# A change to a kernel

A Trainium2 kernel in raw Bass. Each change is traced through the code before it is run; then its result is given, and at the end why.

## The inputs

From the reference program:

~~~python
kernel_name = 'mk_seq_postln_d1_jaxref_r8_b17c87'
_drawn_inputs = setup_inputs
def setup_inputs(seed: int=0):
    np.random.seed(seed)
    _w = jnp.asarray
    def _L0_attn_setup():
        import jax, jax.numpy as jnp
        import numpy as np
        B, N, D = (8, 128, 512)
        H = 8
        HEAD_DIM = D // H
        E = HEAD_DIM // H
        key = jax.random.key(seed)
        ks = jax.random.split(key, 7)
        s = 0.02
        return {'x': jax.random.normal(ks[0], (B, N, D), dtype=jnp.float32), 'Wqk_w': jax.random.normal(ks[1], (2 * HEAD_DIM, D), dtype=jnp.float32) * s, 'Wqk_b': jnp.zeros((2 * HEAD_DIM,), dtype=jnp.float32), 'Wv_w': jax.random.normal(ks[2], (HEAD_DIM, D), dtype=jnp.float32) * s, 'Wv_b': jnp.zeros((HEAD_DIM,), dtype=jnp.float32), 'Wo_w': jax.random.normal(ks[3], (D, HEAD_DIM), dtype=jnp.float32) * s, 'Wo_b': jnp.zeros((D,), dtype=jnp.float32)}
    _L0_attn_in = _L0_attn_setup()
    def _L0_ffn_setup():
        import jax, jax.numpy as jnp
        import numpy as np
        H = 512
        I = 1792
        G = 128
        def dequant(q, s, g=G):
            O, In = q.shape
            return (q.reshape(O, In // g, g).astype(s.dtype) * s[:, :, None]).reshape(O, In)
        key = jax.random.key(seed)
        ks = jax.random.split(key, 7)
        x = jax.random.normal(ks[0], (2, 256, H), dtype=jnp.float32)
        def mk_qlinear(kq, ksc, out_d, in_d):
            q = jax.random.randint(kq, (out_d, in_d), -8, 8, dtype=jnp.int32)
            s = jax.random.uniform(ksc, (out_d, in_d // G), dtype=jnp.float32, minval=0.005, maxval=0.02)
            return (q, s)
        gate_q, gate_s = mk_qlinear(ks[1], ks[2], I, H)
        up_q, up_s = mk_qlinear(ks[3], ks[4], I, H)
        down_q, down_s = mk_qlinear(ks[5], ks[6], H, I)
        return {'x': x, 'gate_q': gate_q, 'gate_s': gate_s, 'up_q': up_q, 'up_s': up_s, 'down_q': down_q, 'down_s': down_s}
    _L0_ffn_in = _L0_ffn_setup()
    _d = {'L0_attn_x': _L0_attn_in['x'], 'L0_attn_Wqk_w': _L0_attn_in['Wqk_w'], 'L0_attn_Wqk_b': _L0_attn_in['Wqk_b'], 'L0_attn_Wv_w': _L0_attn_in['Wv_w'], 'L0_attn_Wv_b': _L0_attn_in['Wv_b'], 'L0_attn_Wo_w': _L0_attn_in['Wo_w'], 'L0_attn_Wo_b': _L0_attn_in['Wo_b'], 'L0_ffn_gate_q': _L0_ffn_in['gate_q'], 'L0_ffn_gate_s': _L0_ffn_in['gate_s'], 'L0_ffn_up_q': _L0_ffn_in['up_q'], 'L0_ffn_up_s': _L0_ffn_in['up_s'], 'L0_ffn_down_q': _L0_ffn_in['down_q'], 'L0_ffn_down_s': _L0_ffn_in['down_s']}
    _x0 = _d['L0_attn_x']
    _d['L0_attn_x'] = jax.random.normal(jax.random.fold_in(jax.random.key(seed), 1), (2, 1024, 512), dtype=_x0.dtype)
    del _x0
    return _d
def setup_inputs(seed=0):
    import zlib
    import numpy as np
    out = dict(_drawn_inputs(seed))
    spreads = {'L0_attn_Wqk_b': (0.0, 0.8), 'L0_attn_Wv_b': (0.0, 0.8), 'L0_attn_Wo_b': (0.0, 0.1)}
    factors = {'L0_attn_Wqk_w': 8.0, 'L0_attn_Wv_w': 8.0, 'L0_attn_Wo_w': 8.0}
    for name, (base, spread) in spreads.items():
        noise = np.random.default_rng([zlib.crc32(name.encode()), seed]).standard_normal(out[name].shape)
        drawn = base * np.exp(spread * noise) if base else spread * noise
        out[name] = jnp.asarray(drawn.astype(out[name].dtype))
    for name, factor in factors.items():
        out[name] = (out[name] * factor).astype(out[name].dtype)
    return out
~~~

## The kernel

This version passes the check below. Parts that the changes do not touch are left out, as marked.

~~~python
from contextlib import ExitStack
import numpy as np
import concourse.bass as bass
from concourse import mybir
ALU = mybir.AluOpType
ACT = mybir.ActivationFunctionType
F32 = mybir.dt.float32
F16 = mybir.dt.float16
I32 = mybir.dt.int32
AX = mybir.AxisListType
P = 128
B, N, D = 2, 1024, 512
T = B * N
H, E = 8, 8
HD = H * E
I = 1792
C = D // P
G = I // P
TB = 512
# ... lines 20 to 26 stand in the diff
PARTS = 4 * (1 + N // TB)
VC = 32
HG = 4
NG = H // HG
STEPS = NG * KT
# ... lines 32 to 38 stand in the diff
HELD = 4
# ... lines 40 to 46 stand in the diff
            return ctx.enter_context(nc.sbuf_tensor(name, shape, dt))
        def sem(name):
            return ctx.enter_context(nc.semaphore(name))
        stack = [sb(f"stack{b}", [P, 2 * TH * N], F16) for b in range(B)]
        qs = [stack[b][:, 0:TH * N].rearrange("p (k t n) -> p k t n", k=N // TB, t=TH) for b in range(B)]
        ks = [stack[b][:, TH * N:].rearrange("p (t n) -> p t n", t=TH) for b in range(B)]
# ... lines 53 to 61 left out
        gamma = sb("gamma", [P, B], F32)
        arena = sb("arena", [P, NB, C * TB], F32)
        xt = [arena[:, k, :].rearrange("p (c n) -> p c n", c=C) for k in range(2)]
        vst = [arena[:, 2 + b, :].rearrange("p (k h v) -> p k h v", k=KT, h=H) for b in range(B)]
        x1t = [arena[:, k, :].bitcast(F16).rearrange("p (t m n) -> p t m n", t=BT, n=P) for k in range(NB)]
        x1v = [arena[:, k, :].bitcast(F16).rearrange("p (t s c n) -> p s c t n", t=BT, s=2, c=C) for k in range(NB)]
        x1 = sb("x1", [P, T // P, D], F32)
# ... lines 69 to 71 left out
        wg = sb("wg", [P, C, I], F16)
        wu = sb("wu", [P, C, I], F16)
        pbuf = sb("pbuf", [P, 4, 2 * TB], F32)
        sg = [pbuf[:, 0, k * TB:(k + 1) * TB] for k in range(2)]
        wob = sb("wob", [P, BT, D], F32)
# ... lines 77 to 83 stand in the diff
        gs_s, us_s = [scales[:, k * G * C:(k + 1) * G * C].rearrange("p (g c) -> p g c", g=G) for k in range(2)]
        ds_s = scales[:, 2 * G * C:].rearrange("p (c g) -> p c g", c=C)
        small = sb("small", [P, 3 * G * C], F32)
        ratio = sb("ratio", [P, 3 * G * C], F32)
        gr, ur = [ratio[:, k * G * C:(k + 1) * G * C].rearrange("p (g c) -> p g c", g=G) for k in range(2)]
        dr = ratio[:, 2 * G * C:].rearrange("p (c g) -> p c g", c=C)
        ident = sb("ident", [P, P], F32)
        mhalf = sb("mhalf", [P, BT], F32)
# ... lines 92 to 99 stand in the diff
        mres = sb("mres", [P, HG * BT], F32)
        mp = sb("mp", [P, 2, 3 * HG * BT], F16)
        mrows = sb("mrows", [3 * HG * BT, 2, P], F16)
        ident16 = sb("ident16", [P, P], F16)
# ... lines 104 to 107 left out
        ps = ctx.enter_context(nc.psum_tensor("ps", [P, 8, TB], F32))
        bank = [ps[:, k, :] for k in range(8)]
        AVB = 6
        VTB = (3, AVB)
        gbank, ubank = (bank[4], bank[7]), (bank[5], bank[6])
        RING = (4, 5, 7)
        s_xt = [[sem(f"xt_loaded{k}_{c}") for c in range(C)] for k in range(2)]
        s_wqk = sem("qk_weights_loaded")
# ... lines 116 to 121 stand in the diff
        s_dq = sem("down_q_loaded")
        s_id = sem("identity_ready")
        s_fill = sem("stack1_filled")
        s_pick = sem("pick_columns_ready")
        s_zero = sem("v_zeroed")
# ... lines 127 to 140 left out
        s_low = sem("qk_low_ready")
        s_put = sem("rows_placed_in_psum")
# ... lines 143 to 149 stand in the diff
        s_mld = [sem(f"max_rows_in_stack{g}") for g in range(NG)]
        s_scf = sem("scores_full")
        s_exp = sem("exp_done")
        s_av = sem("av_step_done")
        s_ave = sem("av_evacuated")
        s_rec = sem("denominators_inverted")
        s_add = sem("attention_added")
# ... lines 157 to 163 left out
        s_x1t = [sem(f"x1t_turned{u}") for u in range(NB)]
# ... lines 165 to 174 left out
        s_tf = sem("results_turned")
        s_tr = sem("results_added")
# ... lines 177 to 221 stand in the diff
            return slice(part, part + 3, 2) if kind == 0 else slice(2 * part, 2 * part + 2)
        def place_rows(engine, jj):
            for kind in range(2):
                for part in range(2):
                    for slot in range(4)[half_slots(kind, part)]:
                        r, at = ROWS * jj + E * slot, kind * HD + jj * HD // 2
                        src = (high, low)[part][at:at + HD // 2, :]
                        if kind:
                            engine.dma_start(ks[1][r:r + E, :, :], src).then_inc(s_stk1[jj], 16)
# ... lines 231 to 234 left out
        def first_unit(n):
            u, r = divmod(n, H * BT * 2)
            g, r = divmod(r, FG)
            tt, r = divmod(r, BT * 4)
            qt, r = divmod(r, 4)
            half, jj = divmod(r, 2)
# ... lines 241 to 249 stand in the diff
                    blk = t // G - 1
                    turns[blk] = p
                    slots[p] = [[], [("turn", blk, 0)], [("turn", blk, 1)], [("turn", blk, 2), ("turn", blk, 3)]]
                elif t < TILES and t + LAG <= p:
# ... lines 254 to 258 left out
        slots, turns = slots_of_periods()
# ... lines 260 to 265 left out
        def _(sp):
            def load_xt(b):
                for k in range(2):
                    if b == 0 and k == 0:
                        sp.dma_start(wqk_s[:], wqkT).then_inc(s_wqk, 16)
                    for c in range(C):
                        q0 = (2 * b + k) * TB
                        sp.dma_start(xt[k][:, c, :], xT[c, :, q0:q0 + TB]).then_inc(s_xt[k][c], 16)
                    if b == 0 and k == 0:
                        sp.dma_start(bqk_s[:], bqk).then_inc(s_bqk, 16)
            load_xt(0)
            sp.dma_start(wv_s[:], wvT).then_inc(s_wv, 16)
            sp.dma_start(bv_s[:], bv).then_inc(s_wv, 16)
# ... lines 279 to 288 stand in the diff
                    sp.dma_start(qs[b][r:r + 3, k, 2 * g:2 * g + 2, :],
                                 mrows[6 * BT * jj:6 * BT * (jj + 1), f % 2, :]).then_inc(s_mld[g], 16)
            max_rows(0)
            sp.dma_start(gs_s[:], gs).then_inc(s_sc, 16)
            sp.dma_start(us_s[:], us).then_inc(s_sc, 16)
            sp.dma_start(ds_s[:], ds).then_inc(s_sc, 16)
            sp.dma_start(x1[:, 0:8, :], x[0:8].rearrange("t p n -> p t n")).then_inc(s_x[0], 16)
            sp.wait_ge(s_low, 3)
# ... lines 297 to 313 stand in the diff
                max_rows(f)
                if f == 5:
                    turn_x1(0)
            for u in range(1, NB):
                turn_x1(u)
            for blk in range(NB - 1):
                sp.wait_ge(s_res, BT * (blk + 1))
                sp.dma_start(out[blk * BT:(blk + 1) * BT].rearrange("t p n -> p t n"),
                             x1[:, blk * BT:(blk + 1) * BT, :]).then_inc(s_out, 16)
            for t in range(T // P - BT, T // P):
                sp.wait_ge(s_res, t + 1)
                sp.dma_start(out[t], x1[:, t, :]).then_inc(s_out, 16)
            sp.wait_ge(s_out, 16 * (NB - 1 + BT))
        @block.gpsimd
        def _(pool):
# ... lines 329 to 389 left out
            def x1_parts(u, t):
# ... lines 391 to 394 left out
                nc.gpsimd.tensor_copy(split[:, t, 0, :], x1[:, n, :]).then_inc(s_hi, 1)
# ... lines 396 to 398 left out
            def apply(n, done, tiles=range(BT)):
                pool.wait_ge(s_rstd, n + 1)
                for t in tiles:
                    x1_t = x1[:, (n % NB) * BT + t, :]
                    nc.gpsimd.tensor_scalar(x1_t, x1_t, mv[:, t, 0:1], rstd[:, t:t + 1], ALU.subtract, ALU.mult)\
# ... lines 404 to 415 stand in the diff
                        add_attention(u, t)
                if f == 4:
# ... lines 418 to 447 left out
        def _(act):
# ... lines 449 to 462 left out
            def high_parts(b):
# ... lines 464 to 466 left out
                for k in range(2):
                    cols = slice(k * TB, (k + 1) * TB)
                    if b:
# ... lines 470 to 472 left out
                        nc.scalar.activation(high[:, cols], qkf[:, cols], ACT.Copy).then_inc(s_high, 1)
# ... lines 474 to 476 left out
            def keep(n):
                kind, k, t = placed[n]
                act.wait_ge(s_put, n + 1)
                if kind:
                    nc.scalar.activation(ks[0][:, t, k * TB:(k + 1) * TB], bank[PUT[n % 3]], ACT.Identity,
# ... lines 482 to 516 stand in the diff
                    wo_out(u, k)
                if kind == "M":
                    max_out(u)
# ... lines 520 to 526 left out
                keep(n)
            project_v(0)
# ... lines 529 to 546 stand in the diff
                  .then_inc(s_gs[t % 2], 1)
            def silu(t):
# ... lines 549 to 553 left out
            def down_out(t, c):
                blk, i = divmod(t, G)
                act.wait_ge(s_df[c], t + 1)
                if i < G - 1:
                    dst, scl = bank[c], dr[:, c, i:i + 1]
                else:
                    dst, scl = y[:, blk % 2, c, :], ds_s[:, c, i:i + 1]
                    if blk >= 2:
                        act.wait_ge(s_tf, BT * (blk - 1))
# ... lines 563 to 570 stand in the diff
                if p < TILES:
                    scale_gate(p, 0)
# ... lines 573 to 583 left out
        def _(pe):
            def projections(b):
                def qk(k, c):
# ... lines 587 to 590 left out
                    mm = nc.tensor.matmul(bank[k], wqk_s[:, c, :], xt[k][:, c, :], start=(c == 0), stop=(c == C - 1))
                    if c == C - 1:
                        mm.then_inc(s_proj, 1)
                def v(c):
                    for k in range(2):
                        mm = nc.tensor.matmul(bank[2][k * HD:(k + 1) * HD, :], wv_s[:, c, :], xt[k][:, c, :],
# ... lines 597 to 621 left out
            def put(n):
                kind, k, t = placed[n]
# ... lines 624 to 629 left out
                for part in range(2):
                    mm = nc.tensor.matmul(bank[PUT[n % 3]], pick[:, kind, part, t, :],
                                          (high, low)[part][:, k * TB:(k + 1) * TB], start=(part == 0), stop=(part == 1))
                mm.then_inc(s_put, 1)
            def first_pass(n):
                u, g, tt, qt, half, jj = first_unit(n)
                b, k = divmod(u, N // TB)
                t = 2 * g + tt
                if b == 0 and qt == 0 and jj == 0:
                    pe.wait_ge(s_kept, 3 * t + 2 + half if k == 0 else 3 * TH + t + 1)
                elif n == 2 * H * BT * 2:
# ... lines 641 to 677 stand in the diff
                b, k = divmod(u, N // TB)
# ... lines 679 to 686 stand in the diff
                    pe.wait_ge(s_projr, 6)
# ... lines 688 to 697 stand in the diff
                pe.wait_ge(s_exp, 2 * n + 2)
                if n == 0:
# ... lines 700 to 709 stand in the diff
            pe.wait_ge(s_still, 1)
            for _ in range(10):
                nc.tensor.matmul(bank[7], still[:, 0:P], still[:], start=True, stop=True)
# ... lines 713 to 724 left out
            for n, use in enumerate(before):
                ring_use(*use)
# ... lines 727 to 743 stand in the diff
                    pe.wait_ge(s_gs[t % 2], C * (t // 2) + c)
                for a in range(2):
                    mm = nc.tensor.matmul(gbank[t % 2], wg[:, c, i * P:(i + 1) * P], x1v[blk][:, a, c, :, :],
                                          start=(c == 0 and a == 0), stop=(a == 1), skip_group_check=True)
                mm.then_inc(s_gf[t % 2], 1)
            def up(t, c):
                blk, i = divmod(t, G)
                if t >= 2 or c:
                    pe.wait_ge(s_us[t % 2], C * (t // 2) + c)
                elif t == 1:
                    pe.wait_ge(s_ave, NB * NG)
                for a in range(2):
                    mm = nc.tensor.matmul(ubank[t % 2], wu[:, c, i * P:(i + 1) * P], x1v[blk][:, a, c, :, :],
                                          start=(c == 0 and a == 0), stop=(a == 1), skip_group_check=True)
                mm.then_inc(s_uf[t % 2], 1)
            def down(t, c):
                blk, i = divmod(t, G)
                if c == 0:
# ... lines 762 to 768 stand in the diff
                    pe.wait_ge(s_tr, BT * (blk - 1) + c + 1)
                for a in range(2):
# ... lines 771 to 777 stand in the diff
                    mm = nc.tensor.transpose(bank[k][:, c * P:(c + 1) * P], y[:, blk % 2, c, k * P:(k + 1) * P],
                                             ident[:])
# ... lines 780 to 793 stand in the diff
                for k, (group, c) in enumerate(((gate, 0), (up, 0), (gate, 1), (up, 1))):
                    if p < TILES:
# ... lines 796 to 798 left out
                    slot(p, k)
        @block.vector
# ... lines 801 to 810 stand in the diff
                for k in range(2):
                    dve.wait_ge(s_projr, 3 * b + k + 1)
                    nc.vector.tensor_reduce(tops[:, k:k + 1], qkf[:, k * TB:(k + 1) * TB], AX.X, ALU.max,
# ... lines 814 to 816 left out
            def scale_row(b):
                dve.wait_ge(s_turned, b + 1)
                src = bank[3][0:1, 0:P].rearrange("p (a n) -> p a n", a=2)
                nc.vector.tensor_reduce(row[:, 0:2], src, AX.X, ALU.max).then_inc(s_row, 1)
# ... lines 821 to 829 left out
            def place_scales(b):
# ... lines 831 to 834 left out
                nc.vector.tensor_copy(gamma[:, b:b + 1], bank[3][:, P + 2:P + 3]).then_inc(s_unit, 1)
            def low_parts():
                dve.wait_ge(s_unit, 3)
                for k in range(2):
                    cols = slice(k * TB, (k + 1) * TB)
                    dve.wait_ge(s_high, k + 1)
                    nc.vector.scalar_tensor_tensor(out=low[:, cols], in0=qkf[:, cols], scalar=unit[:, 0:1],
                                                   in1=high[:, cols], op0=ALU.mult, op1=ALU.subtract).then_inc(s_low, 1)
            def place_v(b):
                dve.wait_ge(s_vt, b + 1)
                for k in range(2):
                    src = bank[VTB[b]].rearrange("p (t k h e) -> p t k h e", t=BT, k=2, h=H)[:, :, k, :, :]
                    nc.vector.tensor_copy(vst[b][:, k * BT:(k + 1) * BT, :, 0:E], src).then_inc(s_vc, 1)
# ... lines 848 to 871 stand in the diff
            def mean_variance(n):
                dve.wait_ge(s_bn, BT * (n + 1))
                if n > NB:
                    dve.wait_ge(s_res, BT * (n - NB))
# ... lines 876 to 886 left out
            def scale_ratios():
# ... lines 888 to 890 left out
                nc.vector.tensor_scalar(small[:], small[:], TINY * TINY / 4, TINY, ALU.is_lt, ALU.mult).then_inc(s_raw, 1)
                dve.wait_ge(s_raw, 2)
                nc.vector.tensor_tensor(scales[:], small[:], scales[:], ALU.add).then_inc(s_raw, 1)
# ... lines 894 to 896 left out
                for first, last, n in ((0, 2 * G * C, C), (2 * G * C, 3 * G * C, G)):
                    own, after, to = [tile[:, first:last].rearrange("p (a n) -> p a n", n=n)
                                      for tile in (scales, small, ratio)]
                    nc.vector.tensor_tensor(to[:, :, 0:n - 1], own[:, :, 0:n - 1], after[:, :, 1:n], ALU.mult)\
                      .then_inc(s_ratio, 1)
            row_maxima(0)
# ... lines 903 to 917 stand in the diff
                    row_maxima(1)
                if n == 38:
                    scale_row(1)
# ... lines 921 to 928 stand in the diff
                    for k in range(2):
# ... lines 930 to 936 stand in the diff
                if t == 0 and c == 0:
                    dve.wait_ge(s_ratio, 2)
                nc.vector.tensor_scalar(ubank[t % 2], ubank[t % 2], ur[:, t % G, c:c + 1], None, ALU.mult)\
                  .then_inc(s_us[t % 2], 1)
            def product(t):
                dve.wait_ge(s_uf[t % 2], C * (t // 2 + 1))
                dve.wait_ge(s_gs[t % 2], C * (t // 2 + 1))
                nc.vector.scalar_tensor_tensor(out=sg[t % 2], in0=ubank[t % 2], scalar=us_s[:, t % G, C - 1:C],
                                               in1=sg[t % 2], op0=ALU.mult, op1=ALU.mult).then_inc(s_us[t % 2], 1)
            def down_out(t, c):
                blk, i = divmod(t, G)
                dve.wait_ge(s_df[c], t + 1)
                if i < G - 1:
                    dst, scl = bank[c], dr[:, c, i:i + 1]
                else:
                    dst, scl = y[:, blk % 2, c, :], ds_s[:, c, i:i + 1]
                    if blk >= 2:
                        dve.wait_ge(s_tf, BT * (blk - 1))
                nc.vector.tensor_scalar(dst, bank[c], scl, None, ALU.mult).then_inc(s_dr[c], 1)
            def add_result(blk, k):
                n = BT * blk + k
                dve.wait_ge(s_tf, n + 1)
                nc.vector.tensor_tensor(x1[:, n, :], bank[k], x1[:, n, :], ALU.add).then_inc(s_tr, 1)
            def result_stats(blk, k):
                n = BT * blk + k
                dve.wait_ge(s_tr, n + 1)
# ... lines 963 to 970 stand in the diff
                        add_result(*args)
            for p in range(PERIODS):
# ... lines 973 to 1005 left out
            for k in range(BT):
                x1_t = x1[:, (NB - 1) * BT + k, :]
                dve.wait_ge(s_rstd, 2 * NB + k)
                nc.vector.tensor_scalar(x1_t, x1_t, mv[:, k, 0:1], rstd[:, k:k + 1], ALU.subtract, ALU.mult)\
                  .then_inc(s_res, 1)
def kernel(L0_attn_x, L0_attn_Wqk_w, L0_attn_Wqk_b, L0_attn_Wv_w, L0_attn_Wv_b, L0_attn_Wo_w, L0_attn_Wo_b,
# ... lines 1012 to 1014 left out
    x = np.asarray(L0_attn_x).reshape(T, D)
    wqk, bqk = np.asarray(L0_attn_Wqk_w), np.asarray(L0_attn_Wqk_b)
# ... lines 1017 to 1025 stand in the diff
        "wqkT": wqk.T.reshape(C, P, 2 * HD).transpose(1, 0, 2),
# ... lines 1027 to 1033 stand in the diff
        "us": np.asarray(L0_ffn_up_s).reshape(G, P, C).transpose(1, 0, 2),
        "dq": np.asarray(L0_ffn_down_q).T.reshape(G, P, D),
        "ds": np.asarray(L0_ffn_down_s).reshape(C, P, G).transpose(1, 0, 2),
# ... lines 1037 to 1039 left out
    args = [nc.dram_tensor(name, a.shape, mybir.dt.from_np(a.dtype), kind="ExternalInput").ap()
# ... lines 1041 to 1045 left out
~~~

## The check

Each version is built for the chip and then run in the instruction-level simulator with its race detector on. The run must end, and the outputs must be finite and agree with the reference within bounds. A version can fail by a data race, a semaphore race, a deadlock, NaN or inf, wrong values, a read of memory that it has not written, or a refusal by the build. The simulator fills memory that was never written with NaN and refuses most reads of bytes that still belong to an earlier tile.

## Change 1, to the kernel above

~~~diff
--- before.py
+++ after.py
@@ -20,7 +20,6 @@
 NB = T // TB
 BT = TB // P
 KT = N // P
-KR = 96
 TH = H // 2
 ROWS = P // 2
 MROW = 4 * E
@@ -32,7 +31,7 @@
 ALL = NB * STEPS
 FG = HG * BT * 2
 FIRST = NB * NG * FG
-AHEAD = FG + 12
+AHEAD = FG + 14
 TILES = NB * G
 LAG = 3
 NM = 6
@@ -40,7 +39,7 @@
 TINY = 2.0 ** -62
 EPS = 1e-5
 MINUS_ONES = float(np.array([0xBC00BC00], np.uint32).view(np.float32)[0])
-def build(nc, x, xT, wqkT, bqk, wvT, bv, woT, gq, gs, uq, us, dq, ds, out):
+def build(nc, x, xT, wqkT, bqk, wvT, bv, woT, bo, gq, gs, uq, us, dq, ds, out):
     ctx = ExitStack()
     with ctx:
         def sb(name, shape, dt):
@@ -77,7 +76,7 @@
         split = sb("split", [P, BT, 2, D], F16)
         wqk_s = sb("wqk_s", [P, C, 2 * HD], F32)
         wv_s = sb("wv_s", [P, C, HD], F32)
-        wo_s = sb("wo_s", [KR, D], F32)
+        wo_s = sb("wo_s", [2 * HD, D], F32)
         bqk_s = sb("bqk_s", [P, 1], F32)
         bv_s = sb("bv_s", [P, 1], F32)
         scales = sb("scales", [P, 3 * G * C], F32)
@@ -92,8 +91,8 @@
         warm = sb("warm", [P, 1], F32)
         still = sb("still", [P, TB], F16)
         avt = sb("avt", [P, 2, TB], F32)
-        att = sb("att", [P, BT, KR], F32)
-        attT = sb("attT", [KR, TB], F32)
+        att = sb("att", [P, BT, HD], F32)
+        attT = sb("attT", [2 * HD, TB // 2], F32)
         rec = sb("rec", [P, BT, HG], F32)
         mxh = sb("mxh", [P, 2, HG * BT, 2], F32)
         mx = sb("mx", [P, 2, HG * BT], F32)
@@ -116,6 +115,8 @@
         s_bqk = sem("qk_bias_loaded")
         s_wv = sem("v_weights_loaded")
         s_wo = sem("out_weights_loaded")
+        s_bo = sem("out_bias_loaded")
+        s_xb = sem("bias_added_to_x")
         s_x = [sem(f"x_loaded{b}") for b in range(B)]
         s_gu = sem("gate_up_loaded")
         s_sc = sem("ffn_scales_loaded")
@@ -143,7 +144,11 @@
         s_kept = sem("rows_kept_in_stack0")
         s_stk1 = [sem(f"rows_in_stack1_half{jj}") for jj in range(2)]
         s_rf = sem("ring_full")
-        s_rr = {"dve": sem("ring_read_by_dve"), "act": sem("ring_read_by_act")}
+        s_rr = sem("first_pass_reduced")
+        s_m0 = sem("first_max_turn_read")
+        s_of = sem("turn_full")
+        s_out = sem("turn_read_by_act")
+        s_norm = sem("attention_normalised")
         s_mxc = sem("maxima_combined")
         s_msp = sem("maxima_split")
         s_mrow = sem("max_parts_ready")
@@ -177,45 +182,59 @@
         s_res = sem("result_ready")
         s_out = sem("output_stored")
         block = ctx.enter_context(nc.Block())
-        def ring_at(n):
-            first = [("first", AHEAD + 4 * n + j, 0) for j in range(4) if AHEAD + 4 * n + j < FIRST]
-            other = []
+        def firsts_at(n, pair):
+            m = AHEAD + 4 * n + 2 * pair
+            return range(m, min(m + 2, FIRST))
+        before = [("first", n) for n in range(AHEAD)]
+        before.insert(FG + 6, ("M", 0))
+        ring_order = before + [("first", n) for n in range(AHEAD, FIRST)]
+        ring_index = {use: i for i, use in enumerate(ring_order)}
+        def ring_bank(*use):
+            return bank[RING[ring_index[use] % 3]]
+        def ring_count(*use):
+            return ring_index[use] + 1
+        def wait_ring_read(engine, kind, n):
+            if kind == "first":
+                engine.wait_ge(s_rr, n + 1)
+            else:
+                engine.wait_ge(s_m0, 1)
+        def turns_at(n, pair):
+            if pair == 0:
+                return []
             f, r = divmod(n + 3, KT)
             if r == 0 and f < NB * NG:
-                other.append(("M", f, 0))
+                return [("M", f, 0)]
             f, r = divmod(n - 9, KT)
-            if r == 0 and 0 <= f:
-                other.append(("avT", f, 0))
+            if r == 0 and f >= 0:
+                return [("avT", f, 0)]
             u, r = divmod(n - STEPS, STEPS)
-            if 0 <= u < NB - 1:
-                if r == 2:
-                    other.append(("attT", u, 0))
-                if r in WO_AT:
-                    other.append(("wo", u, WO_AT.index(r)))
-            return first + other
-        WO_AT = (4, 6, 7, 8)
-        before = [("first", n, 0) for n in range(AHEAD)]
-        before.insert(FG + 4, ("M", 0, 0))
-        tail = [("avT", NB * NG - 1, 0), ("attT", NB - 1, 0)] + [("wo", NB - 1, k) for k in range(BT)]
-        ring_order = before + [use for n in range(ALL) for use in ring_at(n)]
-        BEFORE_TAIL = len(ring_order)
-        ring_order = ring_order + tail
-        ring_index = {use: i for i, use in enumerate(ring_order)}
-        def ring_bank(*use):
-            i = ring_index[use]
-            return bank[RING[i % 3] if i < BEFORE_TAIL else (i - BEFORE_TAIL) % C]
-        def ring_count(*use):
-            return ring_index[use] + 1
-        def reader(use):
-            return "act" if use[0] in ("attT", "wo", "M") else "dve"
-        read_counts = []
-        for i, use in enumerate(ring_order):
-            read_counts.append(1 + sum(reader(other) == reader(use) for other in ring_order[:i]))
-        def wait_read(engine, *use):
-            engine.wait_ge(s_rr[reader(use)], read_counts[ring_index[use]])
-        def wait_ring_read(engine, end):
-            for name in ("dve", "act"):
-                engine.wait_ge(s_rr[name], sum(reader(use) == name for use in ring_order[:end]))
+            if 0 <= u < NB - 1 and r == 2:
+                return [("attT", u, 0)]
+            if 0 <= u < NB - 1 and r in WO_AT:
+                return [("wo", u, WO_AT.index(r))]
+            return []
+        WO_AT = (3, 4)
+        tail = [("avT", NB * NG - 1, 0), ("attT", NB - 1, 0), ("wo", NB - 1, 0), ("wo", NB - 1, 1)]
+        def in_shared_banks():
+            order = []
+            for n in range(ALL):
+                for pair in range(2):
+                    order += [("scores", n, pair)] + turns_at(n, pair)
+            return order + tail
+        shared = in_shared_banks()
+        shared_index = {use: i for i, use in enumerate(shared)}
+        all_turns = [use for use in shared if use[0] != "scores"]
+        turn_count = {use: i + 1 for i, use in enumerate(all_turns)}
+        out_count = {use: i + 1 for i, use in enumerate(use for use in all_turns if use[0] != "avT")}
+        def shared_banks(*use):
+            return 2 * (shared_index[use] % 2)
+        def wait_shared_read(engine, kind, n, k):
+            if kind == "scores":
+                engine.wait_ge(s_exp, 2 * n + k + 1)
+            elif kind == "avT":
+                engine.wait_ge(s_norm, n + 1)
+            else:
+                engine.wait_ge(s_out, out_count[kind, n, k])
         placed = [use for t in range(TH) for use in ((1, 0, t), (0, 0, t), (1, 1, t))] + [(0, 1, t) for t in range(TH)]
         PUT = (0, 1, AVB)
         def half_slots(kind, part):
@@ -241,9 +260,9 @@
             return u, g, tt, qt, half, jj
         def slots_of_periods():
             slots, turns, t = {}, {}, 0
-            ring = {0: [[tail[0]], [], [tail[1]], []], 1: [[use] for use in tail[2:6]]}
+            last = {0: [[], [tail[0]], [], [tail[1]]], 1: [[], [tail[2]], [], [tail[3]]]}
             for p in range(2 * TILES):
-                slots[p] = [[("ring", *use) for use in uses] for uses in ring.get(p, [[]] * C)]
+                slots[p] = [[("tail", *use) for use in uses] for uses in last.get(p, [[]] * C)]
                 if p < HELD or len(turns) == NB:
                     continue
                 if t and t % G == 0 and t // G - 1 not in turns:
@@ -279,10 +298,14 @@
             sp.wait_ge(s_proj, 3)
             load_xt(1)
             sp.dma_start(wo_s[:], woT).then_inc(s_wo, 16)
+            sp.dma_start(wob[:, 0, :], bo).then_inc(s_bo, 16)
             def max_rows(f):
                 u, g = divmod(f, NG)
-                sp.wait_ge(s_rr["act"], read_counts[ring_index["M", f, 0]])
-                sp.wait_ge(s_rf, ring_count("first", (f + 1) * FG - 1, 0))
+                if f:
+                    sp.wait_ge(s_out, out_count["M", f, 0])
+                else:
+                    sp.wait_ge(s_m0, 1)
+                sp.wait_ge(s_rf, ring_count("first", (f + 1) * FG - 1))
                 b, k = divmod(u, N // TB)
                 for jj in range(2):
                     r = ROWS * jj + MROW
@@ -297,17 +320,17 @@
             sp.wait_ge(s_fill, 6)
             place_rows(sp, 1)
             max_rows(1)
-            max_rows(2)
-            max_rows(3)
             for jj in range(2):
                 sp.wait_ge(s_stk1[jj], 16 * PARTS)
             sp.wait_ge(s_vt, B)
             sp.dma_start(x1[:, 8:16, :], x[8:16].rearrange("t p n -> p t n")).then_inc(s_x[1], 16)
+            max_rows(2)
+            max_rows(3)
             def turn_x1(u):
                 for t in range(BT):
                     sp.wait_ge(s_lo, BT * u + t + 1)
                     if u >= 2 and t == 0:
-                        sp.wait_ge(s_av, (u - 1) * 2 * STEPS)
+                        sp.wait_ge(s_av, 2 * (u - 1) * 2 * STEPS)
                     sp.dma_start_transpose(x1t[u][:, t, :, :], split[:, t, :, :].rearrange("p s d -> p (s d)"))\
                         .then_inc(s_x1t[u], 16)
             for f in range(4, NB * NG):
@@ -404,12 +427,19 @@
                       .then_inc(done, 1)
             def add_attention(u, t):
                 n = BT * u + t
-                if t == 0:
-                    pool.wait_ge(s_x[u * TB // N], 16)
-                wait_read(pool, "wo", u, t)
+                pool.wait_ge(s_xb, u * TB // N + 1)
+                pool.wait_ge(s_out, out_count["wo", u, t // 2])
                 nc.gpsimd.tensor_tensor(x1[:, n, :], wob[:, t, :], x1[:, n, :], ALU.add).then_inc(s_add, 1)
+            def add_bias(b):
+                pool.wait_ge(s_bo, 16)
+                pool.wait_ge(s_x[b], 16)
+                half = x1[:, b * N // P:(b + 1) * N // P, :]
+                nc.gpsimd.tensor_tensor(half, half, wob[:, 0:1, :].to_broadcast([P, N // P, D]), ALU.add)\
+                  .then_inc(s_xb, 1)
             for f in range(1, NB * NG):
                 split_max(f)
+                if f <= B:
+                    add_bias(f - 1)
                 u, odd = divmod(f - 3, 2)
                 if f >= 3 and odd == 0:
                     for t in range(BT):
@@ -482,35 +512,40 @@
                                          bias=kbias[:]).then_inc(s_kept, 1)
                 else:
                     nc.scalar.activation(qs[0][:, k, t, :], bank[PUT[n % 3]], ACT.Copy).then_inc(s_kept, 1)
-            def exps(n):
-                for pair in range(2):
-                    pi = 2 * n + pair
-                    act.wait_ge(s_scf, pi + 1)
-                    if n >= 2:
-                        act.wait_ge(s_av, n - 1)
-                    nc.scalar.activation(pbuf[:, pi % 4, :].rearrange("p (a n) -> p a n", a=2),
-                                         ps[:, 2 * (pi % 2):2 * (pi % 2) + 2, :], ACT.Exp,
-                                         scale=gamma[:, n // (ALL // B):n // (ALL // B) + 1]).then_inc(s_exp, 1)
+            def exps(n, pair):
+                pi, at = 2 * n + pair, shared_banks("scores", n, pair)
+                act.wait_ge(s_scf, pi + 1)
+                if n >= 2 and pair == 0:
+                    act.wait_ge(s_av, 2 * (n - 1))
+                nc.scalar.activation(pbuf[:, pi % 4, :].rearrange("p (a n) -> p a n", a=2), ps[:, at:at + 2, :], ACT.Exp,
+                                     scale=gamma[:, n // (ALL // B):n // (ALL // B) + 1]).then_inc(s_exp, 1)
             def av_out(f):
-                act.wait_ge(s_av, (f + 1) * KT)
+                act.wait_ge(s_av, 2 * (f + 1) * KT)
                 if f >= 2:
-                    act.wait_ge(s_rf, ring_count("avT", f - 2, 0))
+                    act.wait_ge(s_of, turn_count["avT", f - 2, 0])
                 nc.scalar.activation(avt[:, f % 2, :], bank[AVB], ACT.Copy).then_inc(s_ave, 1)
+            def first_max_out():
+                act.wait_ge(s_rf, ring_count("M", 0))
+                nc.scalar.activation(mrows[:, 0, :], ring_bank("M", 0)[0:3 * HG * BT, :].bitcast(F16)[:, 0:P],
+                                     ACT.Copy).then_inc(s_m0, 1)
             def max_out(f):
-                act.wait_ge(s_rf, ring_count("M", f, 0))
+                act.wait_ge(s_of, turn_count["M", f, 0])
                 if f >= 2:
                     act.wait_ge(s_mld[f % NG], 16 * 2 * (f // NG))
-                nc.scalar.activation(mrows[:, f % 2, :], ring_bank("M", f, 0)[0:3 * HG * BT, :].bitcast(F16)[:, 0:P],
-                                     ACT.Copy).then_inc(s_rr["act"], 1)
-            def wo_out(u, t):
-                act.wait_ge(s_rf, ring_count("wo", u, t))
+                src = bank[shared_banks("M", f, 0)][0:3 * HG * BT, :].bitcast(F16)[:, 0:P]
+                nc.scalar.activation(mrows[:, f % 2, :], src, ACT.Copy).then_inc(s_out, 1)
+            def wo_out(u, k):
+                act.wait_ge(s_of, turn_count["wo", u, k])
                 if u:
-                    act.wait_ge(s_add, BT * (u - 1) + t + 1)
-                nc.scalar.activation(wob[:, t, :], ring_bank("wo", u, t), ACT.Copy).then_inc(s_rr["act"], 1)
+                    act.wait_ge(s_add, BT * (u - 1) + 2 * k + 2)
+                elif k == 0:
+                    act.wait_ge(s_xb, B)
+                at = shared_banks("wo", u, k)
+                nc.scalar.activation(wob[:, 2 * k:2 * k + 2, :], ps[:, at:at + 2, :], ACT.Copy).then_inc(s_out, 1)
             def att_out(u):
-                act.wait_ge(s_rf, ring_count("attT", u, 0))
-                nc.scalar.activation(attT[:], ring_bank("attT", u, 0)[0:KR, :], ACT.Copy).then_inc(s_rr["act"], 1)
-            def ring_use(kind, u, k):
+                act.wait_ge(s_of, turn_count["attT", u, 0])
+                nc.scalar.activation(attT[:], bank[shared_banks("attT", u, 0)][:, 0:TB // 2], ACT.Copy).then_inc(s_out, 1)
+            def turn_out(kind, u, k):
                 if kind == "attT":
                     att_out(u)
                 if kind == "wo":
@@ -529,18 +564,19 @@
             for n in range(3, len(placed)):
                 keep(n)
             project_qk(1)
-            max_out(0)
+            first_max_out()
             project_v(1)
             high_parts(1)
             for n in range(ALL):
-                exps(n)
-                if n and n % KT == 0:
-                    av_out(n // KT - 1)
-                for use in ring_at(n):
-                    ring_use(*use)
+                for pair in range(2):
+                    exps(n, pair)
+                    if pair and n and n % KT == 0:
+                        av_out(n // KT - 1)
+                    for use in turns_at(n, pair):
+                        turn_out(*use)
             av_out(NB * NG - 1)
             act.wait_ge(s_ratio, 2)
-            act.wait_ge(s_av, ALL)
+            act.wait_ge(s_av, 2 * ALL)
             def scale_gate(t, c):
                 act.wait_ge(s_gf[t % 2], C * (t // 2) + c + 1)
                 nc.scalar.activation(gbank[t % 2], gbank[t % 2], ACT.Copy, scale=gr[:, t % G, c:c + 1])\
@@ -563,8 +599,8 @@
                 nc.scalar.activation(dst, bank[c], ACT.Copy, scale=scl).then_inc(s_dr[c], 1)
             def slot(p, k):
                 for what, *args in slots[p][k]:
-                    if what == "ring":
-                        ring_use(*args)
+                    if what == "tail":
+                        turn_out(*args)
                     if what == "down" and down_by_act(args[1]):
                         down_out(*args)
             for p in range(PERIODS):
@@ -641,37 +677,44 @@
                     for half1 in s_stk1:
                         pe.wait_ge(half1, 16 * PARTS)
                 rows = slice(ROWS * jj, ROWS * (jj + 1))
-                nc.tensor.matmul(ring_bank("first", n, 0), qs[b][rows, k, t, qt * P:(qt + 1) * P],
+                nc.tensor.matmul(ring_bank("first", n), qs[b][rows, k, t, qt * P:(qt + 1) * P],
                                  ks[b][rows, t, half * TB:(half + 1) * TB], start=True, stop=True).then_inc(s_rf, 1)
-            def ring_use(kind, u, k):
-                i = ring_index[kind, u, k]
-                if 3 <= i < BEFORE_TAIL:
-                    wait_read(pe, *ring_order[i - 3])
-                if (kind, u, k) == tail[0]:
-                    pe.wait_ge(s_exp, 2 * ALL)
-                if i >= BEFORE_TAIL + C:
-                    wait_read(pe, *ring_order[i - C])
-                dst = ring_bank(kind, u, k)
+            def turn_maxima(f, dst):
+                pe.wait_ge(s_mrow, f + 1)
+                return nc.tensor.transpose(dst[0:3 * HG * BT, :].bitcast(F16)[:, 0:P], mp[:, f % 2, :], ident16[:])
+            def ring_use(kind, n):
+                i = ring_index[kind, n]
+                if i >= 3:
+                    wait_ring_read(pe, *ring_order[i - 3])
                 if kind == "first":
-                    first_pass(u)
-                    return
+                    first_pass(n)
+                else:
+                    turn_maxima(0, ring_bank("M", 0)).then_inc(s_rf, 1)
+            def turn(kind, u, k):
+                i = shared_index[kind, u, k]
+                wait_shared_read(pe, *shared[i - 2])
+                at = shared_banks(kind, u, k)
+                dst = bank[at]
                 if kind == "M":
-                    pe.wait_ge(s_mrow, u + 1)
-                    mm = nc.tensor.transpose(dst[0:3 * HG * BT, :].bitcast(F16)[:, 0:P], mp[:, u % 2, :], ident16[:])
+                    mm = turn_maxima(u, dst)
                 elif kind == "avT":
                     pe.wait_ge(s_ave, u + 1)
                     for t in range(BT):
                         mm = nc.tensor.transpose(dst[:, t * P:(t + 1) * P], avt[:, u % 2, t * P:(t + 1) * P], ident[:])
                 elif kind == "attT":
-                    wait_read(pe, "avT", NG * u + 1, 0)
-                    for t in range(BT):
-                        mm = nc.tensor.transpose(dst[0:KR, t * P:(t + 1) * P], att[:, t, :], ident[:])
+                    pe.wait_ge(s_norm, NG * (u + 1))
+                    for t in range(0, BT, 2):
+                        mm = nc.tensor.transpose(dst[:, t * HD:(t + 2) * HD],
+                                                 att[:, t:t + 2, :].rearrange("p t n -> p (t n)"), ident[:])
                 else:
                     if k == 0:
                         pe.wait_ge(s_wo, 16)
-                        wait_read(pe, "attT", u, 0)
-                    mm = nc.tensor.matmul(dst, attT[:, k * P:(k + 1) * P], wo_s[:], start=True, stop=True)
-                mm.then_inc(s_rf, 1)
+                        pe.wait_ge(s_out, out_count["attT", u, 0])
+                    for j in range(2):
+                        rows = slice(j * HD, (j + 1) * HD)
+                        mm = nc.tensor.matmul(bank[at + j], attT[rows, k * P:(k + 1) * P], wo_s[rows, :],
+                                              start=True, stop=True)
+                mm.then_inc(s_of, 1)
             def scores(n, pair):
                 u, s = divmod(n, STEPS)
                 g, kt = divmod(s, KT)
@@ -679,8 +722,9 @@
                 pi = 2 * n + pair
                 if kt == 0 and pair == 0:
                     pe.wait_ge(s_mld[g], 16 * 2 * (u + 1))
+                at = shared_banks("scores", n, pair)
                 if pi >= 2:
-                    pe.wait_ge(s_exp, pi - 1)
+                    wait_shared_read(pe, *shared[shared_index["scores", n, pair] - 2])
                 elif pi == 0:
                     pe.wait_ge(s_projr, 5)
                 else:
@@ -688,10 +732,10 @@
                     pe.wait_ge(s_unit, 6)
                 for j in range(2):
                     rows, t = slice(ROWS * j, ROWS * (j + 1)), 2 * g + pair
-                    mm = nc.tensor.matmul(bank[2 * (pi % 2) + j], ks[b][rows, t, kt * P:(kt + 1) * P],
+                    mm = nc.tensor.matmul(bank[at + j], ks[b][rows, t, kt * P:(kt + 1) * P],
                                           qs[b][rows, k, t, :], start=True, stop=True)
                 mm.then_inc(s_scf, 1)
-            def av(n):
+            def av(n, half):
                 u, s = divmod(n, STEPS)
                 g, kt = divmod(s, KT)
                 b = u * TB // N
@@ -700,10 +744,11 @@
                     pe.wait_ge(s_vc, 2 * B)
                 if kt == 0 and n:
                     pe.wait_ge(s_ave, n // KT)
+                lo, hi = half * TB // 2, (half + 1) * TB // 2
                 for j in range(HG):
-                    mm = nc.tensor.matmul(bank[AVB][j * VC:(j + 1) * VC, :], vst[b][:, kt, g * HG + j, :],
-                                          pbuf[:, (2 * n + j // 2) % 4, (j % 2) * TB:(j % 2 + 1) * TB],
-                                          start=(kt == 0), stop=(kt == KT - 1))
+                    mm = nc.tensor.matmul(bank[AVB][j * VC:(j + 1) * VC, lo:hi], vst[b][:, kt, g * HG + j, :],
+                                          pbuf[:, (2 * n + j // 2) % 4, (j % 2) * TB + lo:(j % 2) * TB + hi],
+                                          start=(kt == 0 and half == 0), stop=(kt == KT - 1), skip_group_check=True)
                 mm.then_inc(s_av, 1)
             def piece(p):
                 p[0](*p[1:])
@@ -727,17 +772,16 @@
                 if later and (n < closely or n % 2):
                     piece(later.pop(0))
             for n in range(ALL):
-                uses = ring_at(n)
-                early = 2 if uses and uses[0][0] == "first" else 0
-                scores(n, 0)
-                for use in uses[0:early]:
-                    ring_use(*use)
-                scores(n, 1)
-                for use in uses[early:]:
-                    ring_use(*use)
-                if n:
-                    av(n - 1)
-            av(ALL - 1)
+                for pair in range(2):
+                    scores(n, pair)
+                    for m in firsts_at(n, pair):
+                        ring_use("first", m)
+                    for use in turns_at(n, pair):
+                        turn(*use)
+                    if n:
+                        av(n - 1, pair)
+            for half in range(2):
+                av(ALL - 1, half)
             def gate(t, c):
                 blk, i = divmod(t, G)
                 if t >= 2 or c:
@@ -762,7 +806,7 @@
                     pe.wait_ge(s_ml, t + 1)
                 if t == 0 and c == 0:
                     pe.wait_ge(s_dq, 32)
-                    wait_ring_read(pe, len(ring_order))
+                    pe.wait_ge(s_out, len(out_count))
                 if t:
                     pe.wait_ge(s_dr[c], t)
                 if i == 0 and blk:
@@ -771,7 +815,7 @@
                     mm = nc.tensor.matmul(bank[c], wd[:, i, c * P:(c + 1) * P], mparts[:, a, t % NM, :],
                                           start=(i == 0 and a == 0), stop=(a == 1), skip_group_check=True)
                 mm.then_inc(s_df[c], 1)
-            def turn(blk, k):
+            def turn_result(blk, k):
                 for c in range(C):
                     if k == 0:
                         pe.wait_ge(s_dr[c], G * (blk + 1))
@@ -780,14 +824,14 @@
                 mm.then_inc(s_tf, 1)
             def slot(p, k):
                 for what, *args in slots[p][k]:
-                    if what == "ring":
-                        ring_use(*args)
+                    if what == "tail":
+                        turn(*args)
                     elif what == "down":
                         down(*args)
                     else:
-                        turn(*args)
+                        turn_result(*args)
             pe.wait_ge(s_gu, 16 * 2 * C)
-            wait_ring_read(pe, BEFORE_TAIL)
+            wait_ring_read(pe, "first", FIRST - 1)
             for p in range(PERIODS):
                 if p < TILES and p % G == 0:
                     pe.wait_ge(s_x1t[p // G], 16 * BT)
@@ -801,10 +845,8 @@
         def _(dve):
             nc.vector.memset(still[:].bitcast(F32), 1.0).then_inc(s_still, 1)
             nc.vector.memset(mhalf[:], -0.5).then_inc(s_const, 1)
-            nc.vector.memset(att[:], 0.0).then_inc(s_zero, 1)
             nc.vector.memset(arena[:, 2:4, :], 0.0).then_inc(s_zero, 1)
-            dve.wait_ge(s_zero, 2)
-            nc.vector.memset(att[:, :, HD:HD + 1], 1.0)
+            dve.wait_ge(s_zero, 1)
             for b in range(B):
                 nc.vector.memset(vst[b][:, :, :, E:E + 1], float(HD) ** 0.5)
             def row_maxima(b):
@@ -848,24 +890,26 @@
             def reduce(n):
                 u, g, tt, qt, half, jj = first_unit(n)
                 f, qh = NG * u + g, (2 * jj + tt) * BT + qt
-                dve.wait_ge(s_rf, ring_count("first", n, 0))
-                nc.vector.tensor_reduce(mxh[:, f % 2, qh, half:half + 1], ring_bank("first", n, 0), AX.X, ALU.max)\
-                  .then_inc(s_rr["dve"], 1)
+                dve.wait_ge(s_rf, ring_count("first", n))
+                nc.vector.tensor_reduce(mxh[:, f % 2, qh, half:half + 1], ring_bank("first", n), AX.X, ALU.max)\
+                  .then_inc(s_rr, 1)
             def combine(f):
-                wait_read(dve, "first", (f + 1) * FG - 1, 0)
-                if f >= 2:
-                    dve.wait_ge(s_rf, ring_count("M", f - 2, 0))
+                wait_ring_read(dve, "first", (f + 1) * FG - 1)
+                if f == 2:
+                    dve.wait_ge(s_rf, ring_count("M", 0))
+                elif f > 2:
+                    dve.wait_ge(s_of, turn_count["M", f - 2, 0])
                 nc.vector.tensor_tensor(mx[:, f % 2, :], mxh[:, f % 2, :, 0], mxh[:, f % 2, :, 1], ALU.max)\
                   .then_inc(s_mxc, 1)
             def normalise(f):
-                dve.wait_ge(s_rf, ring_count("avT", f, 0))
+                dve.wait_ge(s_of, turn_count["avT", f, 0])
                 g = f % NG
-                src = ring_bank("avT", f, 0).rearrange("p (t h v) -> p t h v", t=BT, h=HG)
+                src = bank[shared_banks("avT", f, 0)].rearrange("p (t h v) -> p t h v", t=BT, h=HG)
                 nc.vector.reciprocal(rec[:], src[:, :, :, E]).then_inc(s_rec, 1)
                 dve.wait_ge(s_rec, f + 1)
                 dst = att[:, :, g * HG * E:(g + 1) * HG * E].rearrange("p t (h e) -> p t h e", h=HG)
                 nc.vector.tensor_tensor(dst, src[:, :, :, 0:E], rec[:].unsqueeze(3).to_broadcast([P, BT, HG, E]),
-                                        ALU.mult).then_inc(s_rr["dve"], 1)
+                                        ALU.mult).then_inc(s_norm, 1)
             def attention_stats(u, t):
                 dve.wait_ge(s_add, BT * u + t + 1)
                 nc.vector.bn_stats(st[:, t, :], x1[:, u * BT + t, :]).then_inc(s_bn, 1)
@@ -903,15 +947,13 @@
             scale_row(0)
             place_scales(0)
             low_parts()
-            def ring_use(kind, u, k):
-                if kind == "first":
-                    reduce(u)
-                    if (u + 1) % FG == 0:
-                        combine(u // FG)
-                elif kind == "avT":
-                    normalise(u)
+            def first(n):
+                reduce(n)
+                if (n + 1) % FG == 0:
+                    combine(n // FG)
             for n, use in enumerate(before):
-                ring_use(*use)
+                if use[0] == "first":
+                    first(use[1])
                 if n == 7:
                     place_v(0)
                 if n == 32:
@@ -921,8 +963,12 @@
                 if n == 43:
                     place_scales(1)
             for n in range(ALL):
-                for use in ring_at(n):
-                    ring_use(*use)
+                for pair in range(2):
+                    for m in firsts_at(n, pair):
+                        first(m)
+                    for kind, f, _ in turns_at(n, pair):
+                        if kind == "avT":
+                            normalise(f)
                 if n == 0:
                     place_v(1)
                 if n in (STEPS + 9, STEPS + 10):
@@ -930,7 +976,7 @@
                         attention_stats(0, 2 * (n - STEPS - 9) + k)
                 if n == STEPS + 10:
                     mean_variance(0)
-                if n == STEPS:
+                if n == ALL - KT:
                     scale_ratios()
             def scale_up(t, c):
                 dve.wait_ge(s_uf[t % 2], C * (t // 2) + c + 1)
@@ -963,8 +1009,9 @@
                 nc.vector.bn_stats(st[:, k, :], x1[:, n, :]).then_inc(s_bn, 1)
             def slot(p, k):
                 for what, *args in slots[p][k]:
-                    if what == "ring":
-                        ring_use(*args)
+                    if what == "tail":
+                        if args[0] == "avT":
+                            normalise(args[1])
                     elif what == "down" and not down_by_act(args[1]):
                         down_out(*args)
                     elif what == "turn" and args[0] < NB - 1:
@@ -1017,9 +1064,8 @@
     wqk = wqk.reshape(TH, 2, E, 2, D).transpose(3, 1, 2, 0, 4).reshape(2 * HD, D)
     bqk = bqk.reshape(TH, 2, E, 2).transpose(3, 1, 2, 0).reshape(2 * HD, 1)
     bv = np.asarray(L0_attn_Wv_b)
-    wo = np.zeros((KR, D), np.float32)
-    wo[0:HD] = np.asarray(L0_attn_Wo_w).T
-    wo[HD] = np.asarray(L0_attn_Wo_b)
+    wo = np.asarray(L0_attn_Wo_w).T
+    bo = np.asarray(L0_attn_Wo_b).reshape(1, D)
     arrays = {
         "x": x.reshape(T // P, P, D),
         "xT": x.T.reshape(C, P, T),
@@ -1027,7 +1073,8 @@
         "bqk": bqk,
         "wvT": np.asarray(L0_attn_Wv_w).T.reshape(C, P, HD).transpose(1, 0, 2),
         "bv": np.concatenate([bv, bv]).reshape(2 * HD, 1),
-        "woT": wo,
+        "woT": np.concatenate([wo, wo]),
+        "bo": np.broadcast_to(bo, (P, D)),
         "gq": np.asarray(L0_ffn_gate_q).T.reshape(C, P, I),
         "gs": np.asarray(L0_ffn_gate_s).reshape(G, P, C).transpose(1, 0, 2),
         "uq": np.asarray(L0_ffn_up_q).T.reshape(C, P, I),
~~~

### Trace

1. Diff inventory, in order.
- `KR` goes. `AHEAD` becomes 32+14=46. `build` gains `bo`.
- `wo_s` becomes [128,512], `att` [128,4,64] and `attT` [128,256].
- New semaphores are `s_bo`, `s_xb`, `s_rr` (now one), `s_m0`, `s_of`, `s_out` and `s_norm`.
- The ring keeps only the first pass and M 0, on banks 4, 5, 7. All other turns share bank pairs 0-1 and 2-3 with the scores.
- SP loads `bo` into `wob[:, 0, :]`. `max_rows(2)` and `max_rows(3)` move after the x load. `turn_x1` doubles its `s_av` threshold.
- Pool gains `add_bias`. ACT splits `exps` by pair, and `wo_out` moves two tiles.
- PE's `av` is halved by columns, and `wo` uses two row groups.
- DVE drops the `att` memsets, renames its waits and moves `scale_ratios`.
- The host doubles `woT` and adds `bo`.

2. Shared bank order. `in_shared_banks` alternates base 0 and base 2 over all uses. At n=0 the two scores take bases 0 and 2. At n=5, M 1 follows `scores(5,1)` (index 11), so M is index 12 at base 0 and waits on index 10, `scores(5,0)`, by `s_exp` ≥ 11. `scores(6,0)` is index 13 at base 2 and waits for exp(5,1). `scores(6,1)` is index 14 and waits on M 1 by `s_out`. ACT issues exps(5,1), then `turn_out` M, then exps(6,0), so it holds no cycle. The use at i-2 always has the same base, so reuse is ordered.

3. Turn schedule. M sits at n=5,13,...,53, avT at 9,...,57, attT at 18, 34, 50, and wo one and two steps later. No step has two turns. Shared turns number 7+7+3+6=23, plus four in the tail. `out_count` omits avT: M 7, attT 4, wo 8, hence 19.

4. Does halving `av` break accumulation? Each head j owns quadrant 32j. `start=(kt == 0 and half == 0)` clears that quadrant's bits over the whole bank. Half 1 at kt=0 then finds clear bits and overwrites, as the Trainium skill's PSUM page describes for a later group on disjoint columns. Both halves accumulate afterwards. `av` reads both `pbuf` pairs after `s_exp` ≥ 2n+2. ACT's `act.wait_ge(s_av, 2 * (n - 1))` covers both halves of n-2, whose slots it reuses; at n=2 that is 2. Bank 6 is evacuated at 16(f+1), and the next group waits on `s_ave`.

5. Is the attT layout right? Transposing tiles 0,1 fills columns 0:128 and tiles 2,3 fill 128:256, with 64-row halves by tile parity. `wo` k uses rows 64j and writes bank at+j, giving tile 2k+j. That matches `wob[:, 2 * k:2 * k + 2, :]`. The two row groups write different banks, so no row-tile conflict arises. Both heads' groups fill all 64 columns of `att`, so the dropped memset leaves nothing unwritten. `pe.wait_ge(s_norm, NG * (u + 1))` orders the read.

6. Can the bias be overwritten early? `wo_out(0,0)` waits for `s_xb` ≥ 2, after both additions have read `wob[:, 0:1]`. Pool's `add_attention` waits for `s_xb` and for the wo copy. Later rows wait for `s_add` ≥ 4(u-1)+2k+2, which is 4 for u=1, k=1. `add_bias(1)` needs `s_x[1]`, which SP issues after `max_rows(1)`, the stack-1 placements and the V turns; M 1 comes from PE at n=5 and needs only `split_max(1)`. No cycle is visible there.

7. First-pass supply. M f at n=8f-3 has 46+4(8f-2)=32f+38 firsts issued, and needs 32f+32. M 0 moves from ring position 36 to 38, and `reduce`/`combine` use matching counts. The pieces interleaved around position 38 are in left-out lines. Any other waiter of `s_zero`, now incremented once by the printed DVE lines, is also unseen.

8. Arena reuse. `turn_x1(2)` waits for `s_av` 64, and 32 steps × 2 halves is 64. `turn_x1(3)` waits for 128, all steps. Both are right. Tail avT is shared index 151 at base 2 and waits for `scores(63,0)`, index 149. PE's `pe.wait_ge(s_out, len(out_count))` holds `down` on banks 0-3 until all 19 ACT reads.

9. Who owns the name `s_out`? The new line `s_out = sem("turn_read_by_act")` comes before the unchanged `s_out = sem("output_stored")`. Every engine function is defined after both, so every `s_out` is the second semaphore. The first is never touched. ACT's 19 increments and the stores' increments therefore fall on one semaphore.

10. Early waits on it. The first store needs `s_res` ≥ 4, which follows from block 0's `down`, itself behind `s_out` ≥ 19. No store increment precedes the 19th ACT increment, so thresholds 1..19 keep their intended meaning and no deadlock results.

11. The last wait. There are three block stores and four tile stores, 7×16=112, and SP ends with `sp.wait_ge(s_out, 16 * (NB - 1 + BT))`, 112. The semaphore starts the stores at 19 and ends at 131. Six complete stores give 19+96=115 ≥ 112, so the wait can pass with one store not landed. Which six is not fixed: the Trainium skill's DMA page says completion is not FIFO per issuing engine, that each store's increments arrive from engines finishing independently, and that only the full count means all data landed. Partial sums of all seven can meet it too, as 112-19=93 of 112 increments suffice. In the previous version the threshold equalled the total, so only one set could meet it.

12. Weighing. Banks, `av` halves, bias and tail close on printed waits. The shared name is present on every schedule and makes the final wait satisfiable by different sets of increments, leaving an output store uncovered. Values would probably still be right, so the forecast is a semaphore race reported by the detector. A hang through left-out lines is the smaller alternative.

Verdict before the run: it fails with a semaphore race (chance of passing: 8 in 100).

### Result

The version failed with a semaphore race.

~~~text
SemaphoreRace: SP (I-7542) waits for semaphore $193 output_stored >= 112, which can be met by SP (I-164) (incremented it to 35), SP (I-166) (incremented it to 51), SP (I-168) (incremented it to 67), SP (I-170) (incremented it to 83), SP (I-172) (incremented it to 99), SP (I-174) (incremented it to 115) and also by SP (I-166) (incremented it to 51), SP (I-168) (incremented it to 67), SP (I-170) (incremented it to 83), SP (I-172) (incremented it to 99), SP (I-174) (incremented it to 115), SP (I-176) (incremented it to 131): on hardware the wait may pass after either.
~~~

## Trying a fix

Steps 9 and 11 found it: `output_stored` also takes ACT's 19 increments, so the seven stores carry it from 19 to 131. I-164 to I-174 reach 115, already past 112, as I-166 to I-176 may. The stores need a semaphore name of their own.

~~~diff
--- before.py
+++ after.py
@@ -181,5 +181,5 @@
         s_tr = sem("results_added")
         s_res = sem("result_ready")
-        s_out = sem("output_stored")
+        s_out_stored = sem("output_stored")
         block = ctx.enter_context(nc.Block())
         def firsts_at(n, pair):
@@ -343,9 +343,9 @@
                 sp.wait_ge(s_res, BT * (blk + 1))
                 sp.dma_start(out[blk * BT:(blk + 1) * BT].rearrange("t p n -> p t n"),
-                             x1[:, blk * BT:(blk + 1) * BT, :]).then_inc(s_out, 16)
+                             x1[:, blk * BT:(blk + 1) * BT, :]).then_inc(s_out_stored, 16)
             for t in range(T // P - BT, T // P):
                 sp.wait_ge(s_res, t + 1)
-                sp.dma_start(out[t], x1[:, t, :]).then_inc(s_out, 16)
-            sp.wait_ge(s_out, 16 * (NB - 1 + BT))
+                sp.dma_start(out[t], x1[:, t, :]).then_inc(s_out_stored, 16)
+            sp.wait_ge(s_out_stored, 16 * (NB - 1 + BT))
         @block.gpsimd
         def _(pool):
~~~

The stores alone now bring `output_stored` to 7×16=112, so the last wait needs all seven. ACT's 19 increments fall on `turn_read_by_act`, which was already allocated, so the semaphore count stays. The risks are a left-out use of the old name and a fault elsewhere in the change that the first message hid. The printed waits on turns, banks and bias agree, and the final wait was already reached, so a pass is likely. Chance of passing: 90 in 100.

The patched version passed the check.

The pass confirms that the last wait now equals what the stores alone supply, 112, and that no second fault was hidden behind the message; the patched version was not run on a chip. The patch cures the fault: it renames the store semaphore at its declaration and three uses, adds no wait and gives up nothing of the change. The forecast's risk of a left-out use of the old name did not show.

## Why change 1 failed

The message names a wait that two different sets of increments can meet. An increment that a wait for at least a count does not need is safe if it is ordered after the wait, or after the increments that the wait counted. Here ACT's 19 let the threshold be met without one whole store, and the increments of the seven stores are ordered in neither way. The Trainium skill's DMA page gives the hardware ground: completion is not FIFO per issuing engine, and only the full count shows that all data landed. Before the change only the stores raised this semaphore, and their total was the threshold. A chip is exposed as well: SP can pass its last wait with a store still in flight.

The trace in hindsight. The forecast before the first run was right, and step 9 decided it by finding the rebound name.

Step 7's conclusion holds, but its count is too high for the last group. `turns_at` returns nothing for pair 0, so M f is turned in pair 1, after all the firsts of its step. For f from 1 to 6 that gives 46+4(8f-2) = 32f+38 firsts. For f=7 `min(m + 2, FIRST)` caps the number at 256, not 262, and the need of 32f+32 is exactly 256.

Step 7 left open the pieces near ring position 38, which are in left-out lines, and whether `s_zero` has other waiters. The patched version keeps these parts, so the simulator finds no fault in them.

To carry over. When a change adds a semaphore to a long list of declarations, check that its Python name is not bound again further down. If two uses share one semaphore, compare each final wait with the sum of all increments, because a threshold below that sum can leave some DMA uncovered.
